# A change to a kernel

A Trainium2 kernel in raw Bass. Each change is traced through the code before it is run; then its result is given, and at the end why.

## The inputs

From the reference program:

~~~python
kernel_name = 'mk_adaln_attn_ffn_d1_seqx_r4_9fc849'
~~~

The reference program's inputs, by name, type and shape:

~~~text
x: float32 [8, 512, 256]
itok_B_0_7: int32 [8]
L0_cond_weight: float32 [8, 256, 256]
L0_cond_bias: float32 [8, 256]
L0_attn_W_Q: float32 [256, 256]
L0_attn_W_K: float32 [256, 256]
L0_attn_W_V: float32 [256, 256]
L0_attn_W_o: float32 [256, 256]
L0_cond2_wi: float32 [1024, 256]
L0_cond2_wo: float32 [256, 1024]
L0_cond2_common_wi_a: float32 [16, 256]
L0_cond2_common_wi_b: float32 [1024, 16]
L0_cond2_common_wo_a: float32 [16, 1024]
L0_cond2_common_wo_b: float32 [256, 16]
L0_cond2_experts_wi_a: float32 [8, 16, 256]
L0_cond2_experts_wi_b: float32 [8, 1024, 16]
L0_cond2_experts_wo_a: float32 [8, 16, 1024]
L0_cond2_experts_wo_b: float32 [8, 256, 16]
L0_ffn_w1: float32 [8, 256, 512]
L0_ffn_b1: float32 [8, 512]
L0_ffn_w2: float32 [8, 512, 512]
L0_ffn_b2: float32 [8, 512]
L0_ffn_w3: float32 [8, 512, 256]
L0_ffn_b3: float32 [8, 256]
L0_ffn_gate_w: float32 [256, 8]
L0_ffn_gate_b: float32 [8]
~~~

## The kernel

This version passes the check below. Parts that the changes do not touch are left out, as marked.

~~~python
from contextlib import ExitStack
import concourse.bass as bass
from concourse import mybir
F32 = mybir.dt.float32
F32R = mybir.dt.float32r
BF16 = mybir.dt.bfloat16
I32 = mybir.dt.int32
U32 = mybir.dt.uint32
ALU = mybir.AluOpType
ACT = mybir.ActivationFunctionType
AX = mybir.AxisListType
P = 128
B, S, D = 8, 512, 256
KD = D // P
TB = S // P
HEADS, DH = 16, 16
STRIP = 64
HC = HEADS * STRIP // P
PART = 32
F = 1024
KF = F // P
R = 16
# ... lines 23 to 29 stand in the diff
NT = B * TB
ROW = D + NE
# ... lines 32 to 40 left out
W_PIECE = 512
# ... lines 42 to 44 left out
PV_BANK = 6
PAIRS = HEADS // 2
QUADS = PAIRS // 2
# ... lines 48 to 52 left out
M_ROW = 32
MM_COLS = P + 2 * TB
M_LAG, ST_LAG, PV_LAG, NORM_LAG, SCALE_LAG = 4, 5, 12, 20, 21
STEPS = NORM_LAG + 2 + 6 * (QUADS - 2)
# ... lines 57 to 63 left out
            every(step - SCALE_LAG, 4 * CHUNKS, KD))
PT_SLOTS = 6
# ... lines 66 to 104 stand in the diff
    def take(name, kind):
        bank = rings[kind][turn[kind] % len(rings[kind])]
        turn[kind] += 1
        plan[name] = (bank, uses[bank])
        uses[bank] += 1
    for name in opening(attends, feeds):
        take(name, "linear")
    for step in range(STEPS):
        score, late, m, quad, norm, scale = work_at(step) if attends else (None,) * 6
# ... lines 114 to 119 left out
        if norm is not None:
            take(("nn", norm), "score")
        if scale is not None:
# ... lines 123 to 133 stand in the diff
    end_plan, end_uses = psum_plan(True, True, False)
    last_plan, last_uses = psum_plan(False, True, False)
    def __init__(self, b):
        first, end, last = (isinstance(b, int) and b == i for i in (0, B - 1, B))
        self.n = b
        self.b = None if last else b
        self.p = None if first else b - 1
        self.leads = not end and not last
        self.plan = (Round.first_plan if first else Round.end_plan if end else Round.last_plan if last
                     else Round.full_plan)
        self.opening = opening(not last, not first)
    def fillers(self, step):
        return fillers_at(step, self.b is not None, self.p is not None, self.leads)
    def start(self, i, more=0):
        if isinstance(self.n, int) and self.n == 0:
            return more
        if isinstance(self.n, int) and self.n == B:
            return Round.total(i) - Round.last_uses[i] + more
        return self.n * Round.full_uses[i] + (Round.first_uses[i] - Round.full_uses[i] + more)
    @staticmethod
    def total(i):
        return Round.first_uses[i] + (B - 2) * Round.full_uses[i] + Round.end_uses[i] + Round.last_uses[i]
def build_kernel(nc, xT, x_cond_w, x_cond_b, itok, wq, wk, wv, wo, wi_t, wo_t, lora_at, lora_wb, lora_ao, lora_bo,
# ... lines 157 to 162 left out
    part_a = ExitStack()
    with outer:
        def sb(name, shape, dt, ctx=outer):
            return ctx.enter_context(nc.sbuf_tensor(name, shape, dt))
        def sem(name):
            return outer.enter_context(nc.semaphore(name))
        bank = [outer.enter_context(nc.psum_tensor(f"bank{i}", [P, 512], F32)) for i in range(8)]
# ... lines 170 to 176 left out
        with attn:
# ... lines 178 to 183 left out
            cond_low = sb("cond_low", [P, KD, S], F32R, attn)
        with ExitStack() as weights:
# ... lines 186 to 192 stand in the diff
        wc_sb = sb("wc_sb", [P, KD, D], F32, part_a)
        bc_sb = sb("bc_sb", [P, KD], F32, part_a)
# ... lines 195 to 213 left out
        x_high = sb("x_high", [P, KD, S], F32R, part_a)
# ... lines 215 to 217 left out
        x_low = sb("x_low", [P, KD, S], F32R, part_a)
        wi_high = sb("wi_high", [P, KD, F], F32R, part_a)
        with ExitStack() as shared:
            wi_raw = sb("wi_raw", [P, KD, F], F32, shared)
        wi_low = sb("wi_low", [P, KD, F], F32R, part_a)
        wf_high = sb("wf_high", [P, KF, D], F32R, part_a)
# ... lines 224 to 232 stand in the diff
        with ExitStack() as shared:
            ao_raw = sb("ao_raw", [COPIES * RANK, F], F32, shared)
        ao = sb("ao", [COPIES * RANK, F], F32R, part_a)
# ... lines 236 to 252 stand in the diff
        glog = sb("glog", [P, TB, NE], F32, part_a)
        gmax = sb("gmax", [P, TB], F32, part_a)
# ... lines 255 to 329 left out
        full = [sem(f"bank{i}_filled") for i in range(8)]
        free = [sem(f"bank{i}_drained") for i in range(8)]
        s_itok = sem("s_itok")
        s_const = sem("s_const")
        s_sel_f = sem("s_sel_f")
        s_sel = sem("s_sel")
# ... lines 336 to 346 stand in the diff
        s_lora_i = sem("s_lora_i")
        s_lora_o = sem("s_lora_o")
        s_x1out = sem("s_x1out")
# ... lines 350 to 390 left out
        s_g2 = sem("s_g2")
        s_y = sem("s_y")
# ... lines 393 to 399 stand in the diff
            i, k = rd.plan[name]
            eng.wait_ge(full[i], rd.start(i, k + 1))
        def drained(eng, name, rd):
            i, k = rd.plan[name]
            eng.wait_ge(free[i], rd.start(i, k + 2))
        def vacant(eng, name, rd, after=()):
            least = {rd.plan[name][0]: rd.plan[name][1] + 1}
            for other in after:
                i, k = rd.plan[other]
                least[i] = max(least.get(i, 0), k + 2)
            for i, v in least.items():
                eng.wait_ge(free[i], rd.start(i, v))
        def at_bank(name, rd):
            return bank[rd.plan[name][0]]
        def done(ins, name, rd):
# ... lines 415 to 430 stand in the diff
                yield i, slice(at_col, at_col + (i + 1) * P)
                at_col += (i + 1) * P
# ... lines 433 to 443 left out
        LEAD_BANKS = (3, 7)
# ... lines 445 to 447 left out
        def _(sp):
# ... lines 449 to 451 left out
            def expert_of(b):
                return sp.value_load(itok_sb[0:1, bass.ds(b, 1)], min_val=0, max_val=NE - 1)
            def load_in(b, e):
                sp.dma_start(x_in[:, :, :], xT[bass.ds(b, 1), :, :, :].rearrange("o p k t -> (o p) k t")
                             ).then_inc(s_in, 16)
                sp.dma_start(wc_sb[:, :, :], x_cond_w[bass.ds(e, 1), :, :, :].rearrange("o p k t -> (o p) k t")
                             ).then_inc(s_in, 16)
# ... lines 459 to 465 stand in the diff
            def load_lora_o(e):
                sp.dma_start(ao_raw[:, :], lora_ao[bass.ds(e, 1), :, :].rearrange("o r n -> (o r) n")
                             ).then_inc(s_lora_o, 16)
# ... lines 469 to 484 stand in the diff
                    e_next = expert_of(b + 1)
                    if p is None:
                        filled(sp, conds[-1], rd)
# ... lines 488 to 500 stand in the diff
                    if b is not None:
                        load_res(b)
# ... lines 503 to 515 stand in the diff
                                 h_sb[:, :, :]).then_inc(s_hout, 16)
            e0 = expert_of(0)
# ... lines 518 to 521 left out
            sp.dma_start(mask_f[:, :], maskd).then_inc(s_const, 16)
            sp.dma_start(sel_f[:, :, :], sel).then_inc(s_sel_f, 16)
# ... lines 524 to 532 stand in the diff
            for b in range(1, B - 1):
                turn(Round(b))
            turn(Round(B - 1))
            turn(Round(B))
            sp.wait_ge(s_x1out, 16 * B + 1)
            sp.wait_ge(s_hout, 16 * B + 1)
            for i in range(8):
                sp.wait_ge(full[i], before_b[i])
                sp.wait_ge(free[i], before_b[i] + 1)
# ... lines 542 to 551 left out
            for r in range(NE):
# ... lines 553 to 555 left out
                if r >= W_SLOTS:
                    v_end = sp.value_load(run_end[0:1, r - W_SLOTS:r - W_SLOTS + 1], min_val=0, max_val=TILES)
                    v_out = sp.snap(v_end + before_c[BL3])
                    sp.wait_ge(full[BL3], v_out)
# ... lines 560 to 562 left out
                sp.dma_start(wst[:, (r + 1) % W_SLOTS, :, :].bitcast(F32),
                             wsplit[bass.ds(e_run, 1), :, :, :].rearrange("o p h n -> (o p) h n")).then_inc(s_w, 16)
# ... lines 565 to 567 left out
        def _(pe):
            for i in range(8):
                pe.sem_inc(free[i], 1)
            def mm(*a, **k):
                return nc.tensor.matmul(*a, **k)
            def product(rd, n, piece=None):
# ... lines 574 to 577 left out
                def dst():
                    return at_bank(n, rd)
# ... lines 580 to 589 left out
                elif what in ("q", "k"):
                    if n == ("q", 0) and p is not None:
                        for o in range(KD):
                            drained(pe, ("next", o), Round(b - 1))
# ... lines 594 to 612 left out
                elif what in ("qs", "ks"):
# ... lines 614 to 620 left out
                    for u in range(2):
                        for pair in range(4):
                            rows = slice(PART * pair, PART * (pair + 1))
                            ins = mm(at_bank(quad[pair], rd)[:, :], sel_sb[rows, slot + u, :], parts[rows, c, slot + u, :],
                                     start=(u == 0), stop=(u == 1))
# ... lines 626 to 644 stand in the diff
                    vacant(pe, n, rd)
                    for k in range(KD):
                        ins = mm(dst()[:, :], wo_sb[:, k, m * P:(m + 1) * P], ot_sb[:, k, :],
# ... lines 648 to 666 stand in the diff
                        if m == 0:
                            pe.wait_ge(s_merge_low, (p + 1) * MERGES)
                    per = KF // H_PIECES
                    for j in range(per * piece, per * (piece + 1)):
                        rows = slice(m * P, (m + 1) * P)
# ... lines 672 to 696 left out
            def turn(rd):
# ... lines 698 to 705 left out
                for step in range(STEPS):
# ... lines 707 to 710 left out
                    score, late, m, quad, norm, scale = work_at(step)
# ... lines 712 to 757 left out
                    if scale is not None:
                        n = ("nr", scale)
                        vacant(pe, n, rd)
                        pe.wait_ge(s_rrep, b * KD + scale + 1)
# ... lines 762 to 766 left out
                    if quad is not None:
# ... lines 768 to 770 left out
                        for kb in range(TB):
                            for c in range(4):
# ... lines 773 to 775 left out
                                ins = mm(at_bank(n, rd)[PART * c:PART * (c + 1), kb * P:S],
                                         values.rearrange("p a d -> p (a d)"),
                                         probs_t[:, h % PT_SLOTS, first:first + S - kb * P],
                                         start=(kb == 0), stop=(kb == TB - 1))
# ... lines 780 to 785 stand in the diff
            turn(Round(B))
            pe.wait_ge(s_ohot, 1)
            pe.wait_ge(s_rconst, 16 * N_RC)
            pe.wait_ge(free[PRE_BANK], before_b[PRE_BANK] + 1)
# ... lines 790 to 796 left out
            ins.then_inc(full[PRE_BANK], 1)
            pe.wait_ge(free[ID_BANK], before_b[ID_BANK] + 1)
# ... lines 799 to 813 left out
            def loads_until(j):
                return pe.value_load(nwait[0:1, bass.ds(j, 1)], min_val=16, max_val=16 * NE)
# ... lines 816 to 830 left out
            def dense(dst, high, low, where, first, width, ks):
                for k in range(ks):
                    cols = slice(first + k * width, first + (k + 1) * width)
# ... lines 834 to 881 left out
        def _(act):
            act.sem_inc(s_x1out, 1)
            def cast(b, n):
                act.wait_ge(s_wpiece, b * (16 * W_PIECES) + 16 * (n + 1))
                nc.scalar.copy(w_high[:, :], w_rest[:, :]).then_inc(s_whigh, 1)
            def take(rd, n, piece=None):
# ... lines 888 to 896 left out
                elif what in ("q", "k"):
                    filled(act, n, rd)
                    nc.scalar.copy(parts[:, m, 0 if what == "q" else 2, :], at_bank(n, rd)[:, :]).then_inc(s_hi, 1)
# ... lines 900 to 909 left out
                elif what == "ks" and m % 2 == 0:
                    filled(act, n, rd)
                    ins = nc.scalar.activation(k_sb[:, m, :], at_bank(n, rd)[:, :], ACT.Identity, bias=marks_sb[:, 0:1])
                elif what == "x1t":
# ... lines 914 to 919 stand in the diff
                    return
                elif what == "ht" and m == 1:
# ... lines 922 to 925 left out
                    nc.scalar.activation(gexp[:, :, :], gexp[:, :, :], ACT.Exp).then_inc(s_gexp, 1)
                    return
# ... lines 928 to 949 stand in the diff
                for n in rd.opening:
                    if p is None and n == ("q", 0):
                        act.wait_ge(s_const, 16 * N_CONST)
                        nc.scalar.copy(id_b[:, :], id_f[:, :])
                        nc.scalar.copy(mask_b[:, :], mask_f[:, :]).then_inc(s_idb, 1)
# ... lines 955 to 957 left out
                        nc.scalar.copy(wk_high[:, :, :], wk_raw[:, :, :]).then_inc(s_prep_high, 1)
                        nc.scalar.copy(wv_high[:, :, :], wv_raw[:, :, :]).then_inc(s_prep_high, 1)
                    if p is None and n == ("qs", 0):
# ... lines 961 to 964 left out
                        nc.scalar.copy(sel_sb[:, :, :], sel_f[:, :, :]).then_inc(s_sel, 1)
# ... lines 966 to 968 left out
                for step in range(STEPS):
# ... lines 970 to 975 left out
                    _, late, m, quad, _, _ = work_at(step)
                    if late is not None:
# ... lines 978 to 980 left out
                        for half in range(2):
                            n = ("st", g, u, half)
                            width = key_tiles_width[u]
# ... lines 984 to 986 left out
                    if m is not None:
                        n = ("m", m)
                        filled(act, n, rd)
                        for half in range(2):
                            rows = slice(STRIP * half + M_ROW, STRIP * half + M_ROW + 2)
# ... lines 992 to 1002 left out
                              n, rd)
                    if step in CAST_EARLY and p is not None:
# ... lines 1005 to 1020 stand in the diff
            turn(Round(B - 1))
            turn(Round(B))
# ... lines 1023 to 1027 left out
            def high(j, i, dst, n, s_high):
                act.wait_ge(full[i], fl(i, j))
                nc.scalar.copy(dst[:, :, :].rearrange("p k t -> p (k t)"), bank[i][:, 0:n]).then_inc(s_high, 1)
# ... lines 1031 to 1050 left out
        def _(dve):
            V = nc.vector
            dve.sem_inc(s_hout, 1)
            def low_part(rd, n):
                what, m = n
                p = rd.p
                if what == "x1t":
# ... lines 1058 to 1070 stand in the diff
                what, m = n
                b, p = rd.b, rd.p
# ... lines 1073 to 1082 left out
                elif what == "qs" and m % 2 == 1:
                    filled(dve, n, rd)
                    ins = V.tensor_copy(q_sb[:, m, :], at_bank(n, rd)[:, :])
# ... lines 1086 to 1097 stand in the diff
                    filled(dve, n, rd)
                    ins = V.tensor_tensor(x1t[:, m, :], at_bank(n, rd)[:, :], x1t[:, m, :], ALU.add)
                elif what == "hid" and piece in (None, KD - 1):
                    dve.wait_ge(s_hid_high, p * KF + (m + 1))
# ... lines 1102 to 1111 left out
                elif what == "gate":
# ... lines 1113 to 1115 left out
                    drained(dve, n, rd)
# ... lines 1117 to 1119 left out
                    V.tensor_tensor(gexp[:, :, :], glog[:, :, :], gmax[:, :].unsqueeze(2).to_broadcast([P, TB, NE]),
                                    ALU.subtract).then_inc(s_gneg, 1)
                    return
                elif what == "softmax":
                    dve.wait_ge(s_gexp, p + 1)
                    V.tensor_reduce(gsum[:, :], gexp[:, :, :], AX.X, ALU.add).then_inc(s_gchain, 1)
# ... lines 1126 to 1128 left out
                    V.tensor_tensor(h_sb[:, :, D:ROW], gexp[:, :, :], ginv[:, :].unsqueeze(2).to_broadcast([P, TB, NE]),
                                    ALU.mult).then_inc(s_hdone, 1)
# ... lines 1131 to 1134 left out
            def turn(rd):
                b, p = rd.b, rd.p
                for before, n in zip([None] + rd.opening, rd.opening + [None]):
                    if p is None and n == ("qs", 0):
                        dve.wait_ge(s_sel_f, 32)
                    if p is None and n == ("q", 0):
                        for w, (low, raw, high) in enumerate(((wq_low, wq_raw, wq_high), (wk_low, wk_raw, wk_high),
                                                              (wv_low, wv_raw, wv_high))):
# ... lines 1143 to 1153 stand in the diff
                        for n_fill, piece in rd.fillers(step - 1) if step > 0 else ():
                            take(rd, n_fill, piece)
                        continue
                    score, _, m, _, norm, scale = work_at(step)
                    quad = work_at(step - 1)[3]
                    if quad is not None and quad % 2 == 1:
                        n = ("pv", quad)
                        drained(dve, ("pv", quad - 1), rd)
# ... lines 1162 to 1166 left out
                    if score is not None:
# ... lines 1168 to 1175 left out
                        if u == CHUNKS - 1:
                            drained(dve, ("s", g, u, 1), rd)
# ... lines 1178 to 1183 left out
                    if norm is not None:
# ... lines 1185 to 1190 left out
                        drained(dve, n, rd)
# ... lines 1192 to 1194 left out
                    if scale is not None:
                        n = ("nr", scale)
                        filled(dve, n, rd)
# ... lines 1198 to 1216 stand in the diff
            turn(Round(B - 1))
            turn(Round(B))
# ... lines 1219 to 1225 left out
            for i in range(8):
                dve.wait_ge(full[i], before_b[i])
                dve.wait_ge(free[i], before_b[i] + 1)
            dve.wait_ge(s_rconst, 16 * N_RC)
# ... lines 1230 to 1234 left out
            for c in range(2):
                src = logits if c == 0 else lg2
# ... lines 1237 to 1246 left out
            V.tensor_tensor(hots[:, :, :], hot[0][:, :, :], hot[1][:, :, :], ALU.add).then_inc(s_ohot, 1)
            dve.wait_ge(full[PRE_BANK], before_b[PRE_BANK] + 1)
# ... lines 1249 to 1333 left out
            def low(j, i, dst, top, n, s_high):
# ... lines 1335 to 1379 left out
        def _(pool):
# ... lines 1381 to 1390 left out
            def load_piece(b, piece):
                cols = slice(piece * W_PIECE, (piece + 1) * W_PIECE)
# ... lines 1393 to 1395 left out
            def split_piece(b, piece):
                n = b * W_PIECES + piece
                cols = slice(piece * W_PIECE, (piece + 1) * W_PIECE)
# ... lines 1399 to 1485 left out
def kernel(**inputs):
# ... lines 1487 to 1490 left out
    def chunked(w):
        n, k, m = w.shape
        return w.reshape(n, k // P, P, m).transpose(0, 2, 1, 3)
    def get(name):
        return _np.asarray(inputs[name])
    def both(name):
        common, own = get("L0_cond2_common_" + name), get("L0_cond2_experts_" + name)
        return _np.stack([_np.concatenate([common, e], axis=common.shape.index(R)) for e in own])
    iota = _np.arange(P, dtype=_np.float32)
    data = {
# ... lines 1501 to 1505 left out
        "wk": chunked(get("L0_attn_W_K")[None])[0],
        "wv": chunked(get("L0_attn_W_V")[None])[0],
# ... lines 1508 to 1514 stand in the diff
        "gate_w": chunked(get("L0_ffn_gate_w")[None])[0],
        "gate_b": get("L0_ffn_gate_b").reshape(NE),
# ... lines 1517 to 1522 left out
        "tri": _np.triu(_np.ones((P, P), _np.float32), 1),
        "sel": _np.stack([_np.tile(_np.kron(_np.eye(2), _np.kron(rows, _np.eye(DH))), (4, 1))
# ... lines 1525 to 1531 stand in the diff
        "thr": _np.tile(_np.concatenate([_np.arange(2 * NT) * P, NE - _np.arange(NE), _np.tri(NE).reshape(-1),
                                         _np.arange(NE + 1)]).astype(_np.float32), (P, 1)),
# ... lines 1534 to 1546 left out
~~~

## The check

Each version is built for the chip and then run in the instruction-level simulator with its race detector on. The run must end, and the outputs must be finite and agree with the reference within bounds. A version can fail by a data race, a semaphore race, a deadlock, NaN or inf, wrong values, a read of memory that it has not written, or a refusal by the build. The simulator fills memory that was never written with NaN and refuses most reads of bytes that still belong to an earlier tile.

## Change 1, to the kernel above

~~~diff
--- before.py
+++ after.py
@@ -23,7 +23,8 @@
 RANK = 2 * R
 COPIES = 4
 LORA_PARTS = 4
-MERGES = 8
+BASE_PIECES = 4
+MERGES = KF // 2
 NE = 8
 H = 512
 KH = H // P
@@ -66,39 +67,37 @@
 BEHIND = 8
 HID_EARLY = 4
 H_PIECES = 4
-LOW_PIECES = 4
-HID_STEPS = [[(("hid", j), k) for k in range(KD)] for j in range(HID_EARLY, KF)]
-H_ITEMS = [(("h", t), piece) for t in range(TB) for piece in range(H_PIECES)]
-X1_STEP = [(("x1", t2), 0) for t2 in range(TB // 2)]
-def merge(n):
-    return (("merge", n), 0)
-MID = ([[item] for item in H_ITEMS[:7]] + [[]] + [[item] for item in H_ITEMS[7:12]] + [[]] +
-       [[item] for item in H_ITEMS[12:]] + [[], []])
-TAIL = [[(("next", 0), 0)], [(("next", 0), 1)], [(("next", 1), 0)], [(("next", 1), 1)], [(("ht", 0), 0)], [],
-        [(("ht", 1), 0)], [(("gate", 0), 0)], [(("softmax", 0), 0)]]
-FILL = HID_STEPS + [X1_STEP] + MID + TAIL
-MERGE_STEPS = {4: 0, 7: 1, 10: 2, 14: 3, 25: 4, 27: 5, 29: 6, 31: 7}
-LORA_O_STEPS, LORA_I_STEPS, LORA_FIRST_STEPS = {9: 0, 11: 1}, {19: 0, 21: 1}, {0: 0, 2: 1}
+HID = [[(("hid", j), k) for k in range(KD)] for j in range(HID_EARLY, KF)]
+ROWS = [(("h", t), piece) for t in range(TB) for piece in range(H_PIECES)]
+X1 = [(("x1", t2), 0) for t2 in range(TB // 2)]
+NEXT = [(("next", o), k) for o in range(KD) for k in range(KD)]
+FILL = {0: HID[0], 1: HID[1], 2: HID[2], 3: HID[3], 4: X1, 5: ROWS[0:1], 7: ROWS[1:2], 8: ROWS[2:3], 10: ROWS[3:4], 11: ROWS[4:5],
+        13: ROWS[5:6], 14: ROWS[6:7], 16: ROWS[7:8], 17: ROWS[8:9], 19: ROWS[9:10], 21: ROWS[10:11], 22: ROWS[11:12], 23: ROWS[12:13],
+        25: ROWS[13:15], 26: [ROWS[15], NEXT[0]], 27: NEXT[1:2], 28: NEXT[2:3], 29: [NEXT[3], (("ht", 0), 0)],
+        31: [(("ht", 1), 0)], 32: [(("gate", 0), 0)], 33: [(("softmax", 0), 0)]}
+TAIL_STEP = 26
+MERGE_STEPS = {27: 0, 28: 1, 29: 2, 30: 3}
+LORA_STEPS = {10: 0, 12: 1, 29: 2, 31: 3}
 IN_STEPS = PAIRS // 2
 CAST_STEPS = {9: 0, 15: 1, 21: 2, 27: 3, 32: 4}
 CASTS_AFTER = {("x1t", 1): 5, ("hid", 0): 6}
 CAST_EARLY = {1: 7}
 def fillers_at(step, attends, feeds, leads):
-    merges = [merge(MERGE_STEPS[step])] if attends and step in MERGE_STEPS else []
-    return [(name, piece) for name, piece in FILL[step] if (leads if name[0] == "next" else feeds)] + merges
+    merges = [(("merge", MERGE_STEPS[step]), 0)] if attends and step in MERGE_STEPS else []
+    return [(name, piece) for name, piece in FILL.get(step, []) if (leads if name[0] == "next" else feeds)] + merges
 def opening(attends, feeds):
     quads = [[(w, 4 * c + pair) for pair in range(4)] for c in range(KD) for w in ("qs", "ks")]
     order = [] if feeds else [("cond", o) for o in range(KD)]
     order += [("q", 0), ("k", 0), ("x1t", 0), ("x1t", 1), ("q", 1), ("k", 1), ("v", 0)]
-    order += quads[0] + quads[1] + [("hid", 0), ("v", 1)] + quads[2] + [("hid", 1)] + quads[3]
+    order += quads[0] + [("low_i", 0)] + quads[1] + [("hid", 0), ("v", 1)] + quads[2] + [("hid", 1)] + quads[3]
     order += [("hid", j) for j in range(2, HID_EARLY)]
     ours = ("cond", "q", "k", "v", "qs", "ks")
     return [n for n in order if (attends if n[0] in ours else feeds)]
 def psum_plan(attends, feeds, leads):
-    rings = {"linear": [4, 5, PV_BANK, 0, 1, 2, 3, 7], "score": [0, 1, 2], "filler": [3, 7], "st": [4, 5],
+    rings = {"linear": [4, 5, PV_BANK, 0, 1, 2, 3, 7], "score": [0, 1, 2], "filler": [3, 7], "tail": [3, 7, 0, 1, 2], "st": [4, 5],
              "pv": [PV_BANK]}
     if not attends:
-        rings["filler"] = rings["linear"]
+        rings["filler"] = rings["tail"] = rings["linear"]
     turn = dict.fromkeys(rings, 0)
     uses = [0] * 8
     plan = {}
@@ -123,11 +122,11 @@
             take(("nr", scale), "score")
         for name, piece in fillers_at(step, attends, feeds, leads):
             if piece == 0 and name[0] != "softmax":
-                take(name, "filler")
+                take(name, "tail" if step >= TAIL_STEP else "filler")
         if quad is not None:
             take(("pv", quad), "pv")
     return plan, uses
-assert len(FILL) == STEPS
+assert max(FILL) < STEPS
 class Round:
     first_plan, first_uses = psum_plan(True, False, True)
     full_plan, full_uses = psum_plan(True, True, True)
@@ -186,7 +185,7 @@
             wst = sb("wst", [P, W_SLOTS, 2, W_ALL], F32R, weights)
         attn_space = sb("attn_space", [P, 2, 2, W_ALL], F32)
         behind_attn = sb("behind_attn", [P, BEHIND, S], F32)
-        marks_sb = sb("marks_sb", [P, 5], F32, part_a)
+        marks_sb = sb("marks_sb", [P, 6], F32, part_a)
         mm_sb = sb("mm_sb", [P, MM_COLS], F32R, part_a)
         id_r = sb("id_r", [P, P], F32R, part_a)
         x1t = sb("x1t", [P, KD, S], F32, part_a)
@@ -224,9 +223,8 @@
         with ExitStack() as shared:
             wf_raw = sb("wf_raw", [P, KF, D], F32, shared)
         wf_low = sb("wf_low", [P, KF, D], F32R, part_a)
-        with ExitStack() as shared:
-            at_raw = sb("at_raw", [COPIES * RANK, D], F32, shared)
-        at = sb("at", [COPIES * RANK, D], F32R, part_a)
+        at_raw = sb("at_raw", [P, KD, RANK], F32, part_a)
+        at_cat = sb("at_cat", [P, KD, COPIES, RANK], F32R, part_a)
         with ExitStack() as shared:
             wb_raw = sb("wb_raw", [COPIES * RANK, F], F32, shared)
         wb = sb("wb", [COPIES * RANK, F], F32R, part_a)
@@ -236,17 +234,21 @@
         with ExitStack() as shared:
             bo_raw = sb("bo_raw", [COPIES * RANK, D], F32, shared)
         bo = sb("bo", [COPIES * RANK, D], F32R, part_a)
-        w_stage = sb("w_stage", [P, S], F32, part_a)
+        low_i = sb("low_i", [COPIES * RANK, S], F32R, part_a)
         with ExitStack() as shared:
             parts = sb("parts", [P, KD, 4, S], F32R, shared)
         hid_high = sb("hid_high", [P, KF, S], F32R, part_a)
         with ExitStack() as shared:
             sel_f = sb("sel_f", [P, 4, P], F32, shared)
+        with ExitStack() as shared:
+            wb_top = sb("wb_top", [COPIES * RANK, F], F32R, shared)
         hid_low = sb("hid_low", [P, KF, S], F32R, part_a)
         with ExitStack() as shared:
             mask_f = sb("mask_f", [P, P], F32, shared)
         with ExitStack() as shared:
             lora_top = sb("lora_top", [COPIES * RANK, F], F32R, shared)
+        with ExitStack() as shared:
+            w_stage = sb("w_stage", [P, 2, 2 * D], F32, shared)
         x1_sb = sb("x1_sb", [P, TB, D], F32, part_a)
         h_sb = sb("h_sb", [P, TB, ROW], F32, part_a)
         gw_sb = sb("gw_sb", [P, KD, NE], F32, part_a)
@@ -336,11 +338,14 @@
         s_mid = sem("s_mid")
         s_x_high = sem("s_x_high")
         s_x_low = sem("s_x_low")
+        s_base_high = sem("s_base_high")
+        s_base_low = sem("s_base_low")
         s_stage = sem("s_stage")
         s_merge_high = sem("s_merge_high")
         s_merge_low = sem("s_merge_low")
         s_lora_high = sem("s_lora_high")
         s_lora_low = sem("s_lora_low")
+        s_low_high = sem("s_low_high")
         s_hid_high = sem("s_hid_high")
         s_in = sem("s_in")
         s_xres = sem("s_xres")
@@ -393,7 +398,7 @@
         s_sid = sem("s_sid")
         s_tick = sem("s_tick")
         s_add = sem("s_add")
-        N_CONST, N_MID, N_RC = 5, 3, 5
+        N_CONST, N_MID, N_RC = 5, 4, 5
         BX, BT1, BT2, BL1, BL2, BL3 = 0, 1, 2, 3, 4, 5
         block = outer.enter_context(nc.Block())
         def filled(eng, name, rd):
@@ -415,16 +420,14 @@
             ins.then_inc(full[rd.plan[name][0]], 1)
         def taken(ins, name, rd):
             ins.then_inc(free[rd.plan[name][0]], 1)
+        def base_piece(n):
+            cols = slice(n % 2 * 512, (n % 2 + 1) * 512)
+            return wi_high[:, n // 2, cols], wi_low[:, n // 2, cols], wi_raw[:, n // 2, cols]
         def merged(n):
-            if n < MERGES // 2:
-                k, cols = n % KD, slice(n // KD * S, (n // KD + 1) * S)
-                return wi_high[:, k, cols], wi_low[:, k, cols], wi_raw[:, k, cols], wi_t[:, k, cols]
-            rows = slice(2 * (n - MERGES // 2), 2 * (n - MERGES // 2) + 2)
-            return (*(w[:, rows, :].rearrange("p j d -> p (j d)") for w in (wf_high, wf_low, wf_raw)), wo_t[:, rows, :])
+            rows = slice(2 * n, 2 * n + 2)
+            return tuple(w[:, rows, :].rearrange("p j d -> p (j d)") for w in (wf_high, wf_low, wf_raw))
         def merges(rd, step):
             return [name for name, _ in rd.fillers(step) if name[0] == "merge"] if 0 <= step < STEPS else []
-        lora_i = ((wb_raw, wb, F, 4), (at_raw, at, D, 3))
-        lora_o = ((ao_raw, ao, F, 3), (bo_raw, bo, D, 4))
         def query_tiles(u):
             at_col = 0
             for i in SCORE_CHUNKS[u]:
@@ -459,7 +462,7 @@
                 sp.dma_start(bc_sb[:, :], x_cond_b[bass.ds(e, 1), :, :].rearrange("o p k -> (o p) k")
                              ).then_inc(s_in, 16)
             def load_lora_i(e):
-                sp.dma_start(at_raw[:, :], lora_at[bass.ds(e, 1), :, :].rearrange("o r n -> (o r) n")
+                sp.dma_start(at_raw[:, :, :], lora_at[bass.ds(e, 1), :, :, :].rearrange("o p k r -> (o p) k r")
                              ).then_inc(s_lora_i, 16)
                 sp.dma_start(wb_raw[:, :], lora_wb[bass.ds(e, 1), :, :].rearrange("o r n -> (o r) n")
                              ).then_inc(s_lora_i, 16)
@@ -469,16 +472,13 @@
                 sp.dma_start(bo_raw[:, :], lora_bo[bass.ds(e, 1), :, :].rearrange("o r n -> (o r) n")
                              ).then_inc(s_lora_o, 16)
             def stage(n):
-                sp.dma_start(w_stage[:, :], merged(n)[3].rearrange("p j d -> p (j d)") if n >= MERGES // 2
-                             else merged(n)[3]).then_inc(s_stage, 16)
+                sp.dma_start(w_stage[:, n % 2, :].rearrange("p (j d) -> p j d", j=2), wo_t[:, 2 * n:2 * n + 2, :]
+                             ).then_inc(s_stage, 16)
             def load_res(b):
                 sp.dma_start(x1t[:, :, :], xT[bass.ds(b, 1), :, :, :].rearrange("o p k t -> (o p) k t")
                              ).then_inc(s_xres, 16)
             conds = [("cond", o) for o in range(KD)]
             x1s = [("x1", t2) for t2 in range(TB // 2)]
-            def stage_after(rd, n):
-                drained(sp, ("merge", n), rd)
-                stage((n + 1) % MERGES)
             def turn(rd):
                 b, p = rd.b, rd.p
                 if rd.leads:
@@ -488,13 +488,13 @@
                         for n in conds:
                             drained(sp, n, rd)
                     else:
-                        for i in LEAD_BANKS:
-                            sp.wait_ge(full[i], rd.start(i))
-                            sp.wait_ge(free[i], rd.start(i, 1))
+                        for o in range(KD):
+                            drained(sp, ("next", o), Round(p))
                     load_in(b + 1, e_next)
                 if b is not None and p is not None:
+                    e = expert_of(b)
                     filled(sp, ("merge", MERGES - 1), Round(p))
-                    load_lora_o(expert_of(b))
+                    load_lora_o(e)
                 if p is not None:
                     for n in x1s:
                         drained(sp, n, rd)
@@ -503,13 +503,16 @@
                     sp.dma_start(out[p:p + 1, :, :].rearrange("o (t p) d -> p (o t) d", p=P),
                                  x1_sb[:, :, :]).then_inc(s_x1out, 16)
                 if b is not None:
-                    for n in range(MERGES // 2 - 1):
-                        stage_after(rd, n)
-                    if rd.leads:
-                        filled(sp, ("merge", MERGES // 2 - 1), rd)
-                        load_lora_i(e_next)
-                    for n in range(MERGES // 2 - 1, MERGES if rd.leads else MERGES - 1):
-                        stage_after(rd, n)
+                    if p is not None:
+                        filled(sp, ("hid", KF - 1), rd)
+                        load_lora_i(e)
+                        sp.wait_ge(s_x1out, 16 * (p + 1) + 1)
+                    sp.wait_ge(s_lora_low, LORA_PARTS * b + 2)
+                    stage(0)
+                    stage(1)
+                    for n in range(2, MERGES):
+                        drained(sp, ("merge", n - 2), rd)
+                        stage(n)
                 if p is not None:
                     sp.wait_ge(s_hdone, p + 1)
                     sp.dma_start(hrows[p * S:(p + 1) * S, :].rearrange("(t p) d -> p t d", p=P),
@@ -524,9 +527,9 @@
             sp.dma_start(marks_sb[:, :], marks).then_inc(s_sel_f, 16)
             sp.dma_start(wo_sb[:, :, :], wo).then_inc(s_mid, 16)
             load_lora_i(e0)
-            stage(0)
+            load_lora_o(e0)
             load_res(0)
-            load_lora_o(e0)
+            sp.dma_start(wi_raw[:, :, :], wi_t).then_inc(s_mid, 16)
             sp.dma_start(gw_sb[:, :, :], gate_w).then_inc(s_mid, 16)
             sp.dma_start(gb_sb[:, :], gate_b.partition_broadcast(P)).then_inc(s_mid, 16)
             turn(Round(0))
@@ -626,19 +629,21 @@
                             if u == 1:
                                 done(ins, quad[pair], rd)
                     return
+                elif what == "low_i":
+                    vacant(pe, n, rd)
+                    pe.wait_ge(s_x_low, p * KD + KD)
+                    pe.wait_ge(s_lora_low, LORA_PARTS * p + 3)
+                    for k in range(KD):
+                        for x in (x_high, x_low):
+                            ins = mm(dst()[:, :], at_cat[:, k, :, :].rearrange("p c r -> p (c r)"), x[:, k, :],
+                                     start=(k == 0 and x is x_high), stop=(k == KD - 1 and x is x_low))
                 elif what == "merge":
                     vacant(pe, n, rd)
                     if m == 0:
                         pe.wait_ge(s_lora_low, LORA_PARTS * b + 2)
-                    if m == MERGES // 2:
-                        pe.wait_ge(s_lora_low, LORA_PARTS * b + 4)
-                    if m < MERGES // 2:
-                        k, cols = m % KD, slice(m // KD * S, (m // KD + 1) * S)
-                        ins = mm(dst()[:, :], at[:, k * P:(k + 1) * P], wb[:, cols], start=True, stop=True)
-                    else:
-                        for u in range(2):
-                            j = 2 * (m - MERGES // 2) + u
-                            ins = mm(dst()[:, u * D:(u + 1) * D], ao[:, j * P:(j + 1) * P], bo[:, :], start=True, stop=True)
+                    for u in range(2):
+                        ins = mm(dst()[:, u * D:(u + 1) * D], ao[:, (2 * m + u) * P:(2 * m + u + 1) * P], bo[:, :],
+                                 start=True, stop=True)
                 elif what == "x1t":
                     if m == 0:
                         drained(pe, ("nr", KD - 1), Round(p))
@@ -648,19 +653,17 @@
                                  start=(k == 0), stop=(k == KD - 1))
                 elif what == "hid":
                     if piece in (None, 0):
-                        vacant(pe, n, rd)
-                        if m == 0:
-                            pe.wait_ge(s_x_low, p * KD + KD)
-                            pe.wait_ge(s_merge_low, p * MERGES + 2)
-                        if m == KF // 2:
-                            pe.wait_ge(s_merge_low, p * MERGES + 4)
+                        vacant(pe, n, rd, [("low_i", 0)] if m == 0 else ())
+                    if m == 0:
+                        pe.wait_ge(s_lora_low, LORA_PARTS * p + 4)
                     for k in range(KD) if piece is None else (piece,):
                         cols = slice(m * P, (m + 1) * P)
                         for w, x in ((wi_high, x_high), (wi_high, x_low), (wi_low, x_high)):
-                            ins = mm(dst()[:, :], w[:, k, cols], x[:, k, :], start=(k == 0 and w is wi_high and x is x_high),
-                                     stop=(k == KD - 1 and w is wi_low))
+                            mm(dst()[:, :], w[:, k, cols], x[:, k, :], start=(k == 0 and w is wi_high and x is x_high),
+                               stop=False)
                     if piece not in (None, KD - 1):
                         return
+                    ins = mm(dst()[:, :], wb[:, m * P:(m + 1) * P], low_i[:, :], start=False, stop=True)
                 elif what == "h":
                     if piece == 0:
                         vacant(pe, n, rd, [("hid", j) for j in range(KF)] if m == 0 else ())
@@ -780,6 +783,7 @@
                         done(ins, n, rd)
             turn(Round(0))
             pe.wait_ge(s_mid, 16 * N_MID)
+            pe.wait_ge(s_base_low, BASE_PIECES)
             for b in range(1, B - 1):
                 turn(Round(b))
             turn(Round(B - 1))
@@ -914,6 +918,11 @@
                     drained(act, n, rd)
                     nc.scalar.copy(x_high[:, m, :], x1t[:, m, :]).then_inc(s_x_high, 1)
                     return
+                elif what == "low_i":
+                    filled(act, n, rd)
+                    nc.scalar.activation(low_i[:, :], at_bank(n, rd)[:, :], ACT.Identity, scale=2.0
+                                         ).then_inc(s_low_high, 1)
+                    return
                 elif what == "hid" and piece in (None, KD - 1):
                     filled(act, n, rd)
                     nc.scalar.activation(hid_high[:, m, :], at_bank(n, rd)[:, :], ACT.Relu).then_inc(s_hid_high, 1)
@@ -928,22 +937,31 @@
                 elif what == "x1":
                     if m == 0:
                         act.wait_ge(s_x1out, p * 16 + 1)
-                        act.wait_ge(s_lora_low, LORA_PARTS * p + 4 + (2 if b is not None else 0))
+                        drained(act, ("merge", MERGES - 1), Round(p))
                     filled(act, n, rd)
                     ins = nc.scalar.copy(x1_sb[:, 2 * m:2 * m + 2, :].rearrange("p t d -> p (t d)"), at_bank(n, rd)[:, :])
                 else:
                     return
                 taken(ins, n, rd)
-            def lora_high(parts_of, b, m):
-                raw, _, width, _ = parts_of[m]
-                n = LORA_PARTS * b + (2 if parts_of is lora_o else 0) + m
-                act.wait_ge(s_lora_o if parts_of is lora_o else s_lora_i, 32 * (b + 1))
-                if n:
-                    act.wait_ge(s_lora_low, n)
-                nc.scalar.copy(lora_top[:, 0:width], raw[:, :]).then_inc(s_lora_high, 1)
+            def lora_high(rd, n):
+                b, p = rd.b, rd.p
+                if n < 2:
+                    act.wait_ge(s_lora_o, 32 * (b + 1))
+                    if n == 0 and p is not None:
+                        act.wait_ge(s_x1out, 16 * (p + 1) + 1)
+                    if n == 1:
+                        act.wait_ge(s_lora_low, LORA_PARTS * b + 1)
+                else:
+                    act.wait_ge(s_lora_i, 32 * (b + 1))
+                    if n == 3 and p is not None:
+                        filled(act, ("h", TB - 1), rd)
+                dst, src = ((lora_top[:, :], ao_raw[:, :]), (lora_top[:, 0:D], bo_raw[:, :]),
+                            (at_cat[:, :, :, :], at_raw[:, :, :].unsqueeze(2).to_broadcast([P, KD, COPIES, RANK])),
+                            (wb_top[:, :], wb_raw[:, :]))[n]
+                nc.scalar.copy(dst, src).then_inc(s_lora_high, 1)
             def merge_high(rd, n):
                 drained(act, n, rd)
-                high, _, raw, _ = merged(n[1])
+                high, _, raw = merged(n[1])
                 nc.scalar.copy(high, raw).then_inc(s_merge_high, 1)
             def turn(rd):
                 b, p = rd.b, rd.p
@@ -1005,16 +1023,15 @@
                         cast(p, CAST_EARLY[step])
                     if step in CAST_STEPS:
                         cast(b, CAST_STEPS[step])
-                    if p is None and step in LORA_FIRST_STEPS:
-                        lora_high(lora_i, b, LORA_FIRST_STEPS[step])
-                    if step in LORA_O_STEPS:
-                        if p is not None and LORA_O_STEPS[step] == 0:
-                            act.wait_ge(s_x1out, (p + 1) * 16 + 1)
-                        lora_high(lora_o, b, LORA_O_STEPS[step])
-                    if rd.leads and step in LORA_I_STEPS:
-                        lora_high(lora_i, b + 1, LORA_I_STEPS[step])
+                    if step in LORA_STEPS:
+                        lora_high(rd, LORA_STEPS[step])
                     for n in merges(rd, step - 2):
                         merge_high(rd, n)
+                    if p is None and step < BASE_PIECES:
+                        if step == 0:
+                            act.wait_ge(s_mid, 16 * N_MID)
+                        high, _, raw = base_piece(step)
+                        nc.scalar.copy(high, raw).then_inc(s_base_high, 1)
             turn(Round(0))
             for b in range(1, B - 1):
                 turn(Round(b))
@@ -1058,13 +1075,19 @@
                     dve.wait_ge(s_x_high, p * KD + (m + 1))
                     V.tensor_tensor(x_low[:, m, :], x1t[:, m, :], x_high[:, m, :].bitcast(F32), ALU.subtract
                                     ).then_inc(s_x_low, 1)
-            def lora_low(parts_of, b, m):
-                raw, split, width, mark = parts_of[m]
-                dve.wait_ge(s_lora_high, LORA_PARTS * b + (2 if parts_of is lora_o else 0) + m + 1)
-                V.scalar_tensor_tensor(split[:, :], lora_top[:, 0:width].bitcast(F32), marks_sb[:, mark:mark + 1],
-                                       raw[:, :], ALU.mult, ALU.add).then_inc(s_lora_low, 1)
+            def lora_low(b, n):
+                dve.wait_ge(s_lora_high, LORA_PARTS * b + n + 1)
+                if n == 2:
+                    ins = V.tensor_tensor(at_cat[:, :, 2, :], at_raw[:, :, :], at_cat[:, :, 0, :].bitcast(F32), ALU.subtract)
+                else:
+                    split, high, raw, mark = {0: (ao[:, :], lora_top[:, :], ao_raw[:, :], 3),
+                                              1: (bo[:, :], lora_top[:, 0:D], bo_raw[:, :], 4),
+                                              3: (wb[:, :], wb_top[:, :], wb_raw[:, :], 5)}[n]
+                    ins = V.scalar_tensor_tensor(split, high.bitcast(F32), marks_sb[:, mark:mark + 1], raw,
+                                                 ALU.mult, ALU.add)
+                ins.then_inc(s_lora_low, 1)
             def merge_low(b, n):
-                high, low, raw, _ = merged(n[1])
+                high, low, raw = merged(n[1])
                 dve.wait_ge(s_merge_high, MERGES * b + n[1] + 1)
                 V.tensor_tensor(low, raw, high.bitcast(F32), ALU.subtract).then_inc(s_merge_low, 1)
             def take(rd, n, piece=None):
@@ -1086,12 +1109,18 @@
                 elif what == "ks" and m % 2 == 1:
                     filled(dve, n, rd)
                     ins = V.tensor_scalar(k_sb[:, m, :], at_bank(n, rd)[:, :], marks_sb[:, 0:1], None, ALU.add)
+                elif what == "low_i":
+                    dve.wait_ge(s_low_high, p + 1)
+                    rows = slice(RANK, 2 * RANK)
+                    ins = V.scalar_tensor_tensor(low_i[rows, :], at_bank(n, rd)[rows, :], 2.0, low_i[rows, :].bitcast(F32),
+                                                 ALU.mult, ALU.subtract)
                 elif what == "merge":
                     dve.wait_ge(s_stage, 16 * (MERGES * b + m + 1))
-                    if p is not None:
-                        filled(dve, ("hid", 3) if m < 2 else ("hid", KF - 1) if m < MERGES // 2 else ("h", TB - 1), rd)
+                    if m == 0 and p is not None:
+                        filled(dve, ("h", TB - 1), rd)
                     filled(dve, n, rd)
-                    ins = V.scalar_tensor_tensor(merged(m)[2], at_bank(n, rd)[:, :], 2.0, w_stage[:, :], ALU.mult, ALU.add)
+                    ins = V.scalar_tensor_tensor(merged(m)[2], at_bank(n, rd)[:, :], 2.0, w_stage[:, m % 2, :],
+                                                 ALU.mult, ALU.add)
                 elif what == "x1t":
                     if m == 0:
                         dve.wait_ge(s_xres, p * 16 + 16)
@@ -1143,11 +1172,11 @@
                             dve.wait_ge(s_prep_high, w + 1)
                             V.scalar_tensor_tensor(low[:, :, :], raw[:, :, :], DH ** -0.5 if w == 0 else 1.0,
                                                    high[:, :, :].bitcast(F32), ALU.mult, ALU.subtract).then_inc(s_prep, 1)
-                    if n == ("hid", 0):
+                    if n == ("low_i", 0):
                         low_part(rd, before)
                     if n is not None:
                         take(rd, n)
-                    if before is not None and n != ("hid", 0):
+                    if before is not None and n != ("low_i", 0):
                         low_part(rd, before)
                 for step in range(STEPS):
                     if b is None:
@@ -1198,19 +1227,17 @@
                         taken(V.tensor_tensor(ot_sb[:, scale, :], ot_sb[:, scale, :], at_bank(n, rd)[:, :], ALU.mult), n, rd)
                     for n_fill, piece in rd.fillers(step - 1) if step > 0 else ():
                         take(rd, n_fill, piece)
-                    if p is None and step - 1 in LORA_FIRST_STEPS:
-                        lora_low(lora_i, b, LORA_FIRST_STEPS[step - 1])
-                    if step - 1 in LORA_O_STEPS:
-                        lora_low(lora_o, b, LORA_O_STEPS[step - 1])
-                    if rd.leads and step - 1 in LORA_I_STEPS:
-                        lora_low(lora_i, b + 1, LORA_I_STEPS[step - 1])
+                    if step - 1 in LORA_STEPS:
+                        lora_low(b, LORA_STEPS[step - 1])
                     for n in merges(rd, step - 3):
                         merge_low(b, n)
-                for n_fill, piece in rd.fillers(STEPS - 1):
-                    take(rd, n_fill, piece)
-                for step in range(STEPS - 3, STEPS):
-                    for n in merges(rd, step):
-                        merge_low(b, n)
+                    if p is None and 0 < step <= BASE_PIECES:
+                        high, low, raw = base_piece(step - 1)
+                        dve.wait_ge(s_base_high, step)
+                        V.tensor_tensor(low, raw, high.bitcast(F32), ALU.subtract).then_inc(s_base_low, 1)
+                if p is not None:
+                    for n_fill, piece in rd.fillers(STEPS - 1):
+                        take(rd, n_fill, piece)
             turn(Round(0))
             for b in range(1, B - 1):
                 turn(Round(b))
@@ -1508,7 +1535,7 @@
         "wo": chunked(get("L0_attn_W_o").reshape(KD, 2, 4, DH, D).transpose(0, 2, 1, 3, 4).reshape(1, D, D))[0],
         "wi_t": chunked(get("L0_cond2_wi").T[None])[0],
         "wo_t": chunked(get("L0_cond2_wo").T[None])[0],
-        "lora_at": _np.tile(both("wi_a"), (1, COPIES, 1)),
+        "lora_at": chunked(both("wi_a").transpose(0, 2, 1)),
         "lora_wb": _np.tile(both("wi_b").transpose(0, 2, 1), (1, COPIES, 1)),
         "lora_ao": _np.tile(both("wo_a"), (1, COPIES, 1)),
         "lora_bo": _np.tile(both("wo_b").transpose(0, 2, 1), (1, COPIES, 1)),
@@ -1525,7 +1552,8 @@
                           for rows in ([[1, 0, 0, 1]], [[0, 1, 0, 0]], [[1, 1, 0, 0]], [[0, 0, 0, 1]])],
                          axis=1).astype(_np.float32),
         "marks": _np.stack([(iota % STRIP // 2 == M_ROW // 2), (iota % PART < DH), (iota % PART >= DH),
-                            -1.0 * (iota >= 2 * RANK), -1.0 * (iota % (2 * RANK) >= RANK)], axis=1).astype(_np.float32),
+                            -1.0 * (iota >= 2 * RANK), -1.0 * (iota % (2 * RANK) >= RANK), -1.0 * (iota >= 3 * RANK)],
+                           axis=1).astype(_np.float32),
         "iota_r": _np.tile(iota, (P, 1)),
         "iota_t": _np.tile(_np.arange(TW, dtype=_np.float32), (P, 1)),
         "tok": (_np.arange(NT)[None, :] * P + _np.arange(P)[:, None] + 1).astype(_np.float32),
~~~

### Trace

1. Hunks in order.
 - Constants: `MERGES` 8→4, `BASE_PIECES = 4`, new `FILL` dict, and `TAIL_STEP`, `MERGE_STEPS` and `LORA_STEPS`.
 - `opening` gains `("low_i", 0)`. `psum_plan` gains ring "tail" = [3,7,0,1,2].
 - Buffers: `marks_sb` 6 wide, `at_raw`/`at_cat`, `low_i`, `wb_top` under `hid_low`, `w_stage` [P,2,512] under `x1_sb`.
 - Semaphores: `s_base_high/low`, `s_low_high`. `N_MID` becomes 4.
 - SP: new order of loads, with two stages in flight.
 - PE: `low_i` product, `merge` for wo only, `hid` with a closing `wb`×`low_i` matmul.
 - ACT and DVE: `low_i`, LoRA split, base split, merges. Host: `lora_at` layout, sixth mark.

2. Arithmetic of the new split. ACT fills all four copies of `at_cat` with the rounded value. DVE replaces copy 2 by raw−high. The bank rows are then 0-31, 32-63 and 96-127 = Ah·x, and 64-95 = Al·x. ACT writes 2× to `low_i`, and DVE makes rows 32-63 the residual 2·bank−low_i. Mark 5 is −1 for rows ≥96, so `wb` is Wh on 0-95 and Wl on 96-127. The sum is high·Wh + residual·Wh + (Al x)·Wh + high·Wl, the intended value. `base_piece(n)` for n=0..3 covers k 0,1 and both column halves.

3. Operand legality. The residual op reads one PSUM and one SBUF operand, rows 32-63 in both. The `at_cat` copy has three free dims, [2,4,32], and its source is a step-0 broadcast. `lora_at` becomes (8,128,2,32), matching the 4-D rearrange. `hid` opens with `start` on k=0 and closes on the `wb` matmul, with no other group opened in its bank.

4. Does `FILL` cover everything? ROWS 0..15 appear once each (5,7,8,10,11,13,14,16,17,19,21,22,23, then 13 and 14 at 25, 15 at 26). NEXT 0..3 run at 26..29. `STEPS` = 20+2+12 = 34 and max key 33, so the assert holds.

5. Can a tail bank stay open across another user's turn? Takes in a full round before 26: hid4..7, x1 ×2, h0..h3 on banks 3,7 alternately, h3 in 7. Tail: next0→3 (26-27), merge0→7 (27), next1→0 (28-29), merge1→1, ht0→2, merge2→3, merge3→7, ht1→0, gate→1. The work schedule function is partly left out. The constants are consistent with scores ending by 23, m by 25, nn at 32 and nr at 33. Only next1 spans two steps in a score bank (28-29), where no score-ring product would fall. First round: next0→3, merge0→7, next1→0, merge1→1, merge2→2, merge3→3. End round: merge0→3, merge1→7, ht0→0, merge2→1, merge3→2. Each `vacant` waits for all earlier uses of its bank.

6. Last round: "tail" has its own turn over the linear list, so ht0→4, ht1→5, gate→6. h2 and h3 sit in 4 and 5 but close by 26. `vacant` orders the reuse.

7. `low_i` ordering. PE waits `s_x_low` p·2+2 and `s_lora_low` 4p+3. ACT evacuates and increments `s_low_high`, then DVE waits p+1 and increments free. `hid` 0 waits `vacant(..., [("low_i", 0)])`, which includes that drain. In the last round, low_i directly follows x1t 1. `if n == ("low_i", 0): low_part(rd, before)` makes x_low before DVE waits on ACT, so no cycle forms. Rewriting low_i a round later follows `filled(low_i)`, behind the old hid matmuls; MATMULs complete in program order.

8. LoRA buffers. `ao_raw` shares bytes with `ao`, and its load waits `filled(merge 3, Round(p))`. `wb_raw` shares bytes with `wb`; its load waits `filled(("hid", KF - 1), rd)`, PE's last read. `at_cat` is rewritten at step 29 after ACT waited on the low_i fill. Counts: 4b+1..4b+4 from steps 10,12,29,31. `s_lora_i` reaches 32(b+1) by one load pair a round, and the round 0 pair comes from the prologue.

9. `wb_top` lies on the first 4 KiB of `hid_low`. ACT waits `filled(("h", TB - 1), rd)` before writing. DVE reads it at step 32 and writes hid_low later, behind `hid`, for which PE waits `s_lora_low` 4p+4. Round 0: `sel_f` is read by ACT earlier; its last read increments `s_sel`, PE waits for that before `qs`, and ACT later waits on PE's fills.

10. `lora_top`, `w_stage`, `mask_f` and `x1_sb` share bytes, 4096 B at most. ACT n=0 waits `s_x1out` 16(p+1)+1, and n=1 waits DVE's first read. SP stages only after `s_lora_low` 4b+2 and x1out. The next x1 write waits `drained(act, ("merge", MERGES - 1), Round(p))`. Closed at each handover.

11. Merges. DVE m=0 waits `filled(h3)` before overwriting `wf_raw` (= `wf_low`). ACT copies at 29..32, DVE subtracts at 30..33, all inside the loop, so dropping the tail loop loses nothing. `h` waits 4(p+1), and 4 increments occur per round. Slot n%2 is reloaded after `drained(merge n-2)`.

12. Base split. `s_mid` gets wo, wi_raw, gate_w, gate_b = 64 = 16·4. ACT steps 0..3, DVE 1..4, PE `s_base_low` ≥4 before Round(1). The DMAs are all issued before SP's turn(0), so ACT's wait ends.

13. x_in reload now waits for both `next` drains of Round(p). That round leads whenever this one does, so the name exists. Its bias and weights are consumed by then, as far as printed lines show.

14. Does `s_stage` hold? `stage(0)` and `stage(1)` are issued back to back, and DVE's merge 0 waits 16(4b+1). The Trainium skill, in its DMA page, says completion is not FIFO and that two in-flight DMAs sharing a semaphore can fill each other's count. On silicon this wait could pass with part of slot 0 missing. Formerly each stage followed the previous merge's drain. Whether the checker models partial increments or treats one queue's DMAs as ordered is not shown. The dense phase's `s_w` loads, with PE waits at varying multiples of 16 and, in the lines shown, a gate only for `r >= W_SLOTS`, look like the same form, though lines there are left out. This remains open, not closed.

15. Space: `at` and `at_raw` together cost 1024 B, `w_stage` 2048 B. Now 256+1024+2048 B, plus 8 at most for marks: growth about 260 B. The total cannot be formed.

16. Weighing: values, counts, aliases and bank order all close. The riskiest new access is the staged weight read under the shared `s_stage`, which would appear as a semaphore race if the detector counts same-queue DMAs as unordered. The riskiest alias, `wb_top`, is closed by `filled(act, ("h", TB - 1), rd)`. A pass is the likelier forecast, with C as the main alternative.

Verdict before the run: it passes the check (chance of passing: 66 in 100).

### Result

The version failed with a semaphore race.

~~~text
SemaphoreRace: DVE (I-10945) waits for semaphore $125 s_stage >= 16, which can be met by SP (I-126) (incremented it to 16) and also by SP (I-127) (incremented it to 32): on hardware the wait may pass after either.
~~~

## Trying a fix

Step 14 found it: `stage(0)` and `stage(1)`, the message's SP I-126 and I-127, are in flight together on `s_stage`, so DVE merge 0's wait for 16 can count the other slot's increments. Each `w_stage` slot needs its own semaphore and its own count, two loads a round.

~~~diff
--- before.py
+++ after.py
@@ -341,5 +341,5 @@
         s_base_high = sem("s_base_high")
         s_base_low = sem("s_base_low")
-        s_stage = sem("s_stage")
+        s_stage = [sem(f"s_stage{i}") for i in range(2)]
         s_merge_high = sem("s_merge_high")
         s_merge_low = sem("s_merge_low")
@@ -474,5 +474,5 @@
             def stage(n):
                 sp.dma_start(w_stage[:, n % 2, :].rearrange("p (j d) -> p j d", j=2), wo_t[:, 2 * n:2 * n + 2, :]
-                             ).then_inc(s_stage, 16)
+                             ).then_inc(s_stage[n % 2], 16)
             def load_res(b):
                 sp.dma_start(x1t[:, :, :], xT[bass.ds(b, 1), :, :, :].rearrange("o p k t -> (o p) k t")
@@ -1116,5 +1116,5 @@
                                                  ALU.mult, ALU.subtract)
                 elif what == "merge":
-                    dve.wait_ge(s_stage, 16 * (MERGES * b + m + 1))
+                    dve.wait_ge(s_stage[m % 2], 16 * (MERGES // 2 * b + m // 2 + 1))
                     if m == 0 and p is not None:
                         filled(dve, ("h", TB - 1), rd)
~~~

Slot 0 carries merges 0 and 2, slot 1 merges 1 and 3, so the counts are 32b+16 and 32b+32. Each reload follows `drained` of merge n-2, and the next round's follows `s_lora_low`, both behind DVE's earlier wait. Two loads can no longer fill one count. One more semaphore is used. The main risk is a later fault in the merge, tail-bank or LoRA code that this early stop hid, or a left-out use of `s_stage`. Chance of passing: 77 in 100.

The patched version passed the check.

The run confirms that separate semaphores end the reported race and that no other failure then shows in the check; the patched version was not run on a chip. The risk of a left-out use of `s_stage` did not materialise. The patch cures the fault: each wait now counts one slot's loads only. Both slots still load ahead, so no overlap or part of the change is given up, at the price of one more semaphore.

## Why change 1 failed

The rule is in the message and in the Trainium skill's DMA page: two DMAs in flight that share a semaphore can fill each other's count, and stale data was observed on trn2. Before the change, `stage_after` put `drained(sp, ("merge", n), rd)` in front of the next `stage`, and DVE's drain came after its stage wait, so one transfer at a time was outstanding on `s_stage`. A chip would be exposed to stale `w_stage` reads; not run.

The trace in hindsight. Step 14 found the pair, the rule and the former protection, then left it "open, not closed". It set against the rule that the dense phase's `s_w` loads "look like the same form". That rested on lines partly unseen, while the printed part shows a wait on `full[BL3]` before a load once `r >= W_SLOTS`; it could not excuse `s_stage`. Step 16 then said that "values, counts, aliases and bank order all close", which was false for the count of `s_stage`, and forecast a pass although no line had closed the suspicion.

Issue from one queue was no help either: a later DMA's write is not ordered after an earlier one's, and the packets may be spread over several engines.

Step 11 covered slot reuse by `drained(merge n-2)`, which protects the bytes of the slot but not the meaning of the count.

Step 8's "one load pair a round" on `s_lora_i` is a different case: that wait is for the full 32 of both transfers, so it cannot be met by one of them. Step 12's `s_mid` wait for all 64 is likewise sound.

To carry over. When a change turns a single staging buffer into two slots with both DMAs issued ahead, check that a wait for only the first transfer cannot be met by the second; on a shared semaphore it can, so each slot in flight that is waited for separately, not by one wait for the full count of both transfers, needs its own semaphore.
